# A change to a kernel

A Trainium2 kernel in raw Bass. Each change is traced through the code before it is run; then its result is given, and at the end why.

## The inputs

The reference program's inputs, by name, type and shape:

~~~text
x: float32 [4, 512, 256]
cond_2048: float32 [4, 512]
mask_BxSx1_fk1: float32 [4, 512, 1]
mask_BxS_ff1: float32 [4, 512]
L0_cond_ln_w: float32 [256]
L0_cond_ln_b: float32 [256]
L0_cond_Wq: float32 [256, 256]
L0_cond_bq: float32 [256]
L0_cond_Wk: float32 [256, 256]
L0_cond_bk: float32 [256]
L0_cond_Wv: float32 [256, 256]
L0_cond_bv: float32 [256]
L0_cond_W_emb: float32 [512, 512]
L0_cond_b_emb: float32 [512]
L0_cond_ln2_w: float32 [256]
L0_cond_ln2_b: float32 [256]
L0_cond_W_out: float32 [256, 256]
L0_cond_b_out: float32 [256]
L1_cond_norm_w: float32 [256]
L1_cond_norm_b: float32 [256]
L1_cond_q_w: float32 [256, 256]
L1_cond_q_b: float32 [256]
L1_cond_k_w: float32 [256, 256]
L1_cond_k_b: float32 [256]
L1_cond_v_w: float32 [256, 256]
L1_cond_v_b: float32 [256]
L1_cond_emb_w: float32 [512, 512]
L1_cond_emb_b: float32 [512]
L1_cond_sb_norm_w: float32 [256]
L1_cond_sb_norm_b: float32 [256]
L1_cond_out_w: float32 [256, 256]
L1_cond_out_b: float32 [256]
~~~

## The kernel

This version passes the check below. Parts that the changes do not touch are left out, as marked.

~~~python
from contextlib import ExitStack
import numpy as np
import concourse.bass as bass
from concourse import mybir
P = 128
B, T, D, TE = 4, 512, 256, 512
NT = T // P
KT = D // P
H0, DH0 = 8, 32
H1, DH1 = 16, 16
G, HG = 4, 4
EPS = 1e-5
MASKED = 1.0e6
N_COLS = 46
SPLIT = 6 * DH1
# ... lines 16 to 20 left out
PLACES_Q = (slice(0, 3), slice(3, 5), slice(5, 6))
PLACES_K = (slice(1, 6, 2), slice(2, 5, 2), slice(0, 1))
# ... lines 23 to 26 left out
AX = mybir.AxisListType
class Signal:
    def __init__(self, sem, per_batch):
        self.sem, self.per_batch = sem, per_batch
    def at(self, b, k):
        return b * self.per_batch + k
class Chain:
    def __init__(self, engine, steps, b):
        self.engine, self.steps, self.b, self.k = engine, steps, b, 0
    def __call__(self, instruction):
        self.k += 1
        instruction.then_inc(self.steps.sem, 1)
        self.engine.wait_ge(self.steps.sem, self.steps.at(self.b, self.k))
def build(nc, a, out):
    with ExitStack() as ctx:
        def sb(name, shape, dt=F32):
            return ctx.enter_context(nc.sbuf_tensor(name, shape, dt))
        def sem(name):
            return ctx.enter_context(nc.semaphore(name))
        def counted(name, per_batch):
            return Signal(sem(name), per_batch)
        consts = sb("consts", [P, 2 * P + B + 2])
        ident = consts[:, 0:P]
# ... lines 50 to 80 left out
        film = by_batch[:, 0:8, :].rearrange("p (i c f) b -> p i c f b", i=2, c=2)
        minus_half = sb("minus_half", [P, NT])
        eps_col = sb("eps_col", [P, NT])
        x = sb("x", [P, B, NT, D])
        xn = [sb("xn_in", [P, NT, D]), sb("xn_mid", [P, NT, D])]
        xn_t = sb("xn_t", [P, KT, T])
        stats = [sb(f"stats{i}", [P, NT, 6]) for i in range(2)]
# ... lines 88 to 93 stand in the diff
        half_h = sb("half_h", [P, KT, T])
        tanh_h = sb("tanh_h", [P, KT, T])
        y = sb("y", [P, NT, D])
        mask1_part = sb("mask1_part", [B, 3, T], BF16)
        qk = sb("qk", [P, KT, 2, T])
        qk_rest = sb("qk_rest", [P, KT, 2, T])
        qk_part = sb("qk_part", [P, 3, KT, 2, T], BF16)
# ... lines 101 to 109 left out
        v1 = sb("v1", [P, NT, H1, 32])
# ... lines 111 to 118 left out
        qv = in_probs(0, 4).rearrange("p (n d) -> p n d", d=2 * D)
        k_exp = in_probs(4, KT).rearrange("p (f t) -> p f t", t=T)
        q_exp = in_probs(6, 2).rearrange("p (n d) -> p n d", d=D)
        q_t = sb("q_t", [P, KT, T])
        k_tok = sb("k_tok", [P, NT, D])
        mask0_wide = sb("mask0_wide", [P, T])
        att = sb("att", [P, KT, P])
# ... lines 126 to 128 left out
        q_max = sb("q_max", [P, NT, H0])
        q_sum = sb("q_sum", [P, NT * H0])
        q_rec = sb("q_rec", [P, NT * H0])
        ps = ctx.enter_context(nc.psum_tensor("ps", [P, 8, 512], F32))
        scratch = nc.dram_tensor("scratch", (KT, 2, SPLIT, P // DH1, T), BF16, kind="Internal").ap()
# ... lines 134 to 136 left out
        OUTPUT = 5
        TURNED = 6
        SIDE = 7
        loads = ("cols", "ident", "x_first", "w_k0_qv0", "vectors", "masks", "w_qkv1", "w_emb", "w_out", "x_rest")
# ... lines 141 to 144 left out
        s_v1_clear, s_bias1_read = sem("s_v1_clear"), sem("s_bias1_read")
# ... lines 146 to 148 left out
        rstd_ready = [counted(f"rstd_ready{i}", 1) for i in range(4)]
        xn_ready = [counted(f"xn_ready{i}", NT) for i in range(4)]
# ... lines 151 to 154 left out
        silu_ready = [counted(f"silu_ready{i}", KT) for i in range(2)]
        out_ps = [counted(f"out_ps{i}", 2) for i in range(2)]
        plus_ready = [counted(f"plus_ready{i}", 1) for i in range(2)]
        x_ready = [counted(f"x_ready{i}", 2) for i in range(2)]
        mask0_loaded = counted("mask0_loaded", 16)
        k0_ps = counted("k0_ps", KT)
        qv_ps = counted("qv_ps", NT)
# ... lines 162 to 170 stand in the diff
        q_t_ready = counted("q_t_ready", 1)
        att_ps = counted("att_ps", 1)
        att_ready = counted("att_ready", 1)
        y_ps = counted("y_ps", 1)
        y0_ready = counted("y0_ready", 1)
        qk_ps = counted("qk_ps", 2 * KT)
        qk_ready = counted("qk_ready", 2 * KT)
# ... lines 178 to 189 left out
        max_row_ps = counted("max_row_ps", G)
        max_row_ready = counted("max_row_ready", G)
        max_loaded = [counted(f"max_loaded{g}", 2 * 16) for g in range(G)]
        s_ps = counted("s_ps", G * NT * HG)
        probs_ready = counted("probs_ready", G * NT * HG)
        probs_used = counted("probs_used", G * NT)
        o_copied = counted("o_copied", G)
# ... lines 197 to 212 stand in the diff
        block = ctx.enter_context(nc.Block())
        rows = lambda v: v.rearrange("(c p) n -> p c n", p=P)
# ... lines 215 to 221 stand in the diff
                both(b)
        def maxima_at(pre, att_b, s):
            g, m = divmod(s + 2 + NT, HG)
            if g < G:
                return (att_b, g, m)
            return (pre, g - G, m)
        def rows_turned_at(pre, att_b, s):
# ... lines 229 to 239 left out
        def _(sp):
            def load(name, dst, src):
                sp.dma_start(dst, src).then_inc(loaded[name], 16)
            def load_mask(b):
                sp.dma_start(mask0_wide[:, :], a["mask_BxSx1_fk1"][b].rearrange("t a -> a t").to_broadcast([P, T])
# ... lines 245 to 250 left out
            load("ident", consts[:, :], a["consts"])
            load("vectors", vec[:, :], a["vectors"].rearrange("(a n) -> a n", a=1).to_broadcast([P, 5 * D]))
# ... lines 253 to 269 left out
            def keep(b, f, part):
                ready = (part0_ready, part1_ready, part2_ready)[part]
                for side, places in enumerate((PLACES_Q[part], PLACES_K[part])):
# ... lines 273 to 276 left out
                    sp.dma_start(to, qk_part[:, part, f, side, :].unsqueeze(1).to_broadcast([P, n, T])
                                 ).then_inc(part_kept[f].sem, 16)
            def load_stack(b, g):
                f, h = divmod(g * HG, P // DH1)
# ... lines 281 to 284 left out
                sp.dma_start(k_stack[R_MASK:R_MASK + 3, g * HG:(g + 1) * HG, :],
                             mask1_scratch[bass.ds(b, 1)].rearrange("a r t -> r a t").to_broadcast([3, HG, T])
# ... lines 287 to 293 left out
            def turn(pre, att_b, post, beside=lambda s: None):
# ... lines 295 to 303 left out
                if pre is not None:
                    keep(pre, 0, 1)
                    keep(pre, 0, 2)
                    if att_b is None:
                        sp.wait_ge(s_mask_kept, 16)
                        sp.wait_ge(s_setup_pool, SETUP_POOL)
# ... lines 310 to 321 left out
                if post is not None:
                    sp.wait_ge(x_ready[1].sem, x_ready[1].at(post, 2))
                    sp.dma_start(out[post].rearrange("(n p) d -> p n d", p=P), tokens_of(post)).then_inc(stored.sem, 16)
# ... lines 325 to 330 left out
            sp.wait_ge(stored.sem, stored.at(B - 1, 16))
        @block.gpsimd
        def _(pool):
            k0 = [0]
            def link(instruction):
                k0[0] += 1
                instruction.then_inc(s_setup_pool, 1)
# ... lines 338 to 343 stand in the diff
                assert k0[0] == SETUP_POOL
                pool.wait_ge(loaded["masks"], 2 * 16)
                link(nc.gpsimd.tensor_scalar(mask1_rest[:, 0, :], mask1_rows, 1.0, MASKED, ALU.subtract, ALU.mult))
                link(nc.gpsimd.tensor_copy(mask1_part[:, 0, :], mask1_rest[:, 0, :]))
                link(nc.gpsimd.tensor_tensor(mask1_rest[:, 1, :], mask1_rest[:, 0, :], mask1_part[:, 0, :], ALU.subtract))
                link(nc.gpsimd.tensor_copy(mask1_part[:, 1, :], mask1_rest[:, 1, :]))
                link(nc.gpsimd.tensor_tensor(mask1_rest[:, 2, :], mask1_rest[:, 1, :], mask1_part[:, 1, :], ALU.subtract))
                nc.gpsimd.tensor_copy(mask1_part[:, 2, :], mask1_rest[:, 2, :]).then_inc(s_mask_parts, 1)
            def norm(i, b):
                m = i % 2
# ... lines 354 to 360 stand in the diff
                nc.gpsimd.tensor_tensor(tokens_of(b), tokens_of(b), bias_out[:, layer:layer + 1, :].to_broadcast([P, NT, D]),
                                        ALU.add).then_inc(plus_ready[layer].sem, 1)
            def stage_a(b):
                norm(0, b)
                pool.wait_ge(loaded["vectors"], 16)
                plus_bias(0, b)
                pool.wait_ge(plus_ready[0].sem, plus_ready[0].at(b, 1))
                clear()
                pool.wait_ge(loaded["x_rest"], 16)
            def both(b):
                norm(0, b + 1)
                plus_bias(0, b + 1)
                norm(1, b)
            layer0(pool, stage_a, both)
            def split(b, f):
                pool.wait_ge(part0_ready.sem, part0_ready.at(b, f + 1))
                nc.gpsimd.tensor_tensor(qk_rest[:, f, :, :], qk[:, f, :, :], qk_part[:, 0, f, :, :], ALU.subtract
                                        ).then_inc(rest_ready.sem, 1)
                pool.wait_ge(part1_ready.sem, part1_ready.at(b, f + 1))
                nc.gpsimd.tensor_tensor(qk_part[:, 2, f, :, :], qk_rest[:, f, :, :], qk_part[:, 1, f, :, :], ALU.subtract
                                        ).then_inc(part2_ready.sem, 1)
            def last_b(s):
                if s == Y_AT:
                    norm(1, B - 1)
            def turn(pre, att_b, post, beside=lambda s: None):
                if pre is not None:
# ... lines 387 to 398 stand in the diff
        def _(act):
            act.wait_ge(loaded["cols"], 16)
            nc.scalar.activation(cond_tanh[:, :, :], cond, ACT.Tanh, scale=0.5).then_inc(s_tanh_c, 1)
# ... lines 402 to 407 stand in the diff
                                     scale=film_now[:, f:f + 1]).then_inc(half_ready[layer].sem, 1)
            def tanh(layer, b):
                act.wait_ge(half_ready[layer].sem, half_ready[layer].at(b, KT))
                nc.scalar.activation(tanh_h[:, :, :], half_h[:, :, :], ACT.Tanh).then_inc(tanh_ready[layer].sem, 1)
            def a_exp_k(b):
                for f in range(KT):
# ... lines 414 to 427 stand in the diff
            def modulated(b, bank):
                for f in range(KT):
# ... lines 430 to 435 stand in the diff
                    act.wait_ge(s_part_ps, i + 1)
# ... lines 437 to 453 stand in the diff
                act.wait_ge(qk_ps.sem, qk_ps.at(b, 2 * f + side + 1))
                nc.scalar.activation(qk[:, f, side, :], ps[:, SIDE, :], ACT.Identity, bias=bias_col[:, 1 + side, f:f + 1]
                                     ).then_inc(qk_ready.sem, 1)
            def first_part(b, f):
                if not first(b):
                    act.wait_ge(part_kept[f].sem, part_kept[f].at(b - 1, 3 * 16))
                act.wait_ge(qk_ready.sem, qk_ready.at(b, 2 * f + 2))
                nc.scalar.copy(qk_part[:, 0, f, :, :], qk[:, f, :, :]).then_inc(part0_ready.sem, 1)
            def second_part(b, f):
                act.wait_ge(rest_ready.sem, rest_ready.at(b, f + 1))
                nc.scalar.copy(qk_part[:, 1, f, :, :], qk_rest[:, f, :, :]).then_inc(part1_ready.sem, 1)
            def exponential(b, s, hh):
# ... lines 466 to 471 left out
                nc.scalar.activation(probs[:, s % PROBS, hh, :], ps[:, SCORES + u % 3, :], ACT.Exp
                                     ).then_inc(probs_ready.sem, 1)
            def take_o(b, g):
# ... lines 475 to 479 left out
                nc.scalar.copy(o_sb[:, g % 2, :], ps[:, OUTPUT, :]).then_inc(o_copied.sem, 1)
# ... lines 481 to 509 left out
        def _(dve):
            k0 = [0]
            def link(instruction):
                k0[0] += 1
                instruction.then_inc(s_setup_dve, 1)
                dve.wait_ge(s_setup_dve, k0[0])
            def weights0():
                dve.wait_ge(loaded["cols"], 16)
                nc.vector.tensor_copy(ln_b_wide[:, :, :, :], ln_b[:, :, :].unsqueeze(3).to_broadcast([P, 2, KT, P])
                                      ).then_inc(s_wide, 1)
                dve.wait_ge(s_tanh_c, 1)
                link(nc.vector.memset(cond_t[:, :, :], 0.0))
                now = cond_t[:, :, 0:B]
                link(nc.vector.scalar_tensor_tensor(now, cond_tanh[:, :, :], 1.0, cond, ALU.add, ALU.mult))
                nc.vector.tensor_scalar(now, now, 0.5, None, ALU.mult).then_inc(s_cond_t, 1)
            def gains(layer, weights):
                for f in range(KT):
                    for wt in weights:
                        last = nc.vector.tensor_scalar(wt[:, f, :], wt[:, f, :], ln_w[:, layer, f:f + 1], None, ALU.mult)
                return last
            def biases0():
                dve.wait_ge(s_bias0_ps, 1)
                gains(0, (w_k0, w_qv0)).then_inc(s_weights0, 1)
                nc.vector.tensor_tensor(bias_col[:, 0, :], ps[:, 4, 0:KT], bias_col_in[:, 0, :], ALU.add)
                dve.wait_ge(loaded["vectors"], 16)
                link(nc.vector.tensor_tensor(bias_qv0[:, :], ps[:, 5, :], bias_qv0_in, ALU.add))
            def rest_of_setup():
                dve.wait_ge(loaded["ident"], 16)
                nc.vector.tensor_copy(ident_bf[:, :], ident).then_inc(s_ident_bf, 1)
                dve.wait_ge(s_bias1_ps, 1)
                nc.vector.tensor_tensor(bias_col[:, 1:3, :], ps[:, 4, 32:32 + 2 * KT].rearrange("p (i f) -> p i f", f=KT),
                                        bias_col_in[:, 1:3, :], ALU.add)
                nc.vector.tensor_tensor(bias_v1[:, :], ps[:, 5, D:2 * D], bias_v1_in, ALU.add)
                nc.vector.tensor_tensor(emb[:, :, :, :], ps[:, 4, 0:2 * 4 * B].rearrange("p (i o b) -> p i o b", i=2, o=4),
                                             b_emb[:, :, :].unsqueeze(3).to_broadcast([P, 2, 4, B]), ALU.add
                                        ).then_inc(s_bias1_read, 1)
                link(gains(1, (w_q1, w_k1, w_v1)))
                dve.wait_ge(s_bias1_read, 1)
                link(nc.vector.tensor_scalar(emb_s1[:, :, :, :], emb[:, :, 0:KT, :], 1.0, 0.5, ALU.add, ALU.mult))
                nc.vector.tensor_tensor(film[:, :, 0, :, :], emb_s1[:, :, :, :],
                                        ln2_w[:, :, :].unsqueeze(3).to_broadcast([P, 2, KT, B]), ALU.mult)
                link(nc.vector.tensor_tensor(emb_t[:, :, :, :], emb_s1[:, :, :, :],
                                             ln2_b[:, :, :].unsqueeze(3).to_broadcast([P, 2, KT, B]), ALU.mult))
                for i in range(2):
                    last = nc.vector.scalar_tensor_tensor(film[:, i, 1, :, :], emb[:, i, KT:2 * KT, :], 0.5,
                                                          emb_t[:, i, :, :], ALU.mult, ALU.add)
                last.then_inc(s_setup, 1)
                dve.wait_ge(s_setup, 1)
            def token_stats(i, src, n):
                return nc.vector.bn_stats(stats[i % 2][:, n, :], src[:, n, :])
            def mean_and_variance(i, b):
                m = i % 2
                nc.vector.tensor_copy(spare[:, i:i + 1], stats[m][:, 0, 0:1])
                for n in range(NT):
                    last = nc.vector.bn_aggr(mean_var[m][:, n, :], stats[m][:, n, :])
                last.then_inc(stats_ready[i].sem, 1)
            def norm_stats(i, b, src, step):
                for n in range(NT):
                    last = token_stats(i, src, n)
                step(last)
                mean_and_variance(i, b)
            def norm_tile(i, b, src, n):
                m = i % 2
                if n == 0:
                    dve.wait_ge(stats_ready[i].sem, stats_ready[i].at(b, 1))
                    dve.wait_ge(rstd_ready[i].sem, rstd_ready[i].at(b, 1))
                nc.vector.tensor_scalar(xn[m][:, n, :], src[:, n, :], mean_var[m][:, n, 0:1], rstd[m][:, n:n + 1],
                                        ALU.subtract, ALU.mult).then_inc(xn_ready[i].sem, 1)
            def norm_apply(i, b, src):
                for n in range(NT):
                    norm_tile(i, b, src, n)
            def silu(layer, b, f):
                if f == 0:
                    dve.wait_ge(tanh_ready[layer].sem, tanh_ready[layer].at(b, 1))
                nc.vector.scalar_tensor_tensor(tanh_h[:, f, :], tanh_h[:, f, :], 1.0, half_h[:, f, :],
                                               ALU.add, ALU.mult).then_inc(silu_ready[layer].sem, 1)
            def residual(layer, b, j, bank):
                if j == 0:
                    dve.wait_ge(plus_ready[layer].sem, plus_ready[layer].at(b, 1))
                dve.wait_ge(out_ps[layer].sem, out_ps[layer].at(b, j + 1))
                tiles = x[:, bass.ds(b, 1), 2 * j:2 * j + 2, :].rearrange("p a n d -> p (a n) d")
                nc.vector.tensor_tensor(tiles, ps[:, bank, :].rearrange("p (n d) -> p n d", d=D), tiles,
                                        ALU.add).then_inc(x_ready[layer].sem, 1)
            def this_batch(dst, first, count, b):
                return nc.vector.tensor_copy(dst, by_batch[:, first:first + count, bass.ds(b, 1)].rearrange("p a b -> p (a b)"))
            class A:
                def __init__(self, b):
# ... lines 597 to 604 stand in the diff
                def keys(self, f):
                    dve.wait_ge(k0_ps.sem, k0_ps.at(self.b, f + 1))
                    self.step(nc.vector.scalar_tensor_tensor(k_exp[:, f, :], ps[:, 2 + f, :], bias_col[:, 0, f:f + 1],
                                                             mask0_wide[:, :], ALU.add, ALU.add))
                    nc.vector.tensor_reduce(k_negmax[:, f:f + 1], k_exp[:, f, :], AX.X, ALU.max, negate=True
                                            ).then_inc(k_max_ready.sem, 1)
                    if f == KT - 1:
                        self.step(this_batch(mask_now[:, :], 8, NT, self.b))
# ... lines 613 to 707 stand in the diff
                    last_stage.residual()
            def maximum(b, g, m, n):
                i = (g * HG + m) * NT + n
                dve.wait_ge(a_ps.sem, a_ps.at(b, i + 1))
                nc.vector.tensor_reduce(row_max[:, g, n, m:m + 1], ps[:, MAXIMA + i % 2, :], AX.X, ALU.max
                                        ).then_inc(a_read.sem, 1)
            def split_max(b, g):
                step = Chain(dve, dve_att, b)
                step.k = 2 * g
                dve.wait_ge(a_read.sem, a_read.at(b, (g + 1) * HG * NT))
                step(nc.vector.tensor_scalar(max_part[:, g, :, 0, :], row_max[:, g, :, :], -1.0, None, ALU.mult))
                step(nc.vector.tensor_tensor(max_rest[:, g, :, :], row_max[:, g, :, :], max_part[:, g, :, 0, :], ALU.add))
                nc.vector.tensor_scalar(max_part[:, g, :, 1, :], max_rest[:, g, :, :], -1.0, None, ALU.mult
# ... lines 721 to 727 left out
            def normalise(b, g):
                step = Chain(dve, norm_y, b)
                step.k = g
                dve.wait_ge(o_tp_ps.sem, o_tp_ps.at(b, g + 1))
                o = ps[:, TURNED, :].rearrange("p (n h c) -> p n h c", n=NT, h=HG)
                step(nc.vector.reciprocal(o_rec[:, g, :, :], o[:, :, :, DH1]))
                nc.vector.tensor_tensor(
                    y[:, :, g * HG * DH1:(g + 1) * HG * DH1].rearrange("p n (h l) -> p n h l", l=DH1),
                    o[:, :, :, 0:DH1], o_rec[:, g, :, :].unsqueeze(3).to_broadcast([P, NT, HG, DH1]), ALU.mult
                ).then_inc(y1_done.sem, 1)
            def take_v(b, j):
                dve.wait_ge(v_ps.sem, v_ps.at(b, j + 1))
                nc.vector.tensor_tensor(v_sum[:, 2 * j:2 * j + 2, :], ps[:, SIDE, :].rearrange("p (n d) -> p n d", d=D),
                                        bias_v1[:, :].unsqueeze(1).to_broadcast([P, 2, D]), ALU.add
                                        ).then_inc(v_sum_ready.sem, 1)
                if j == 1:
                    this_batch(mask_now[:, :], 12, NT, b).then_inc(mask_now_ready.sem, 1)
            def mask_v(b, n):
# ... lines 746 to 750 left out
                nc.vector.tensor_scalar(v1[:, n, :, 0:DH1], v_sum[:, n, :].rearrange("p (h l) -> p h l", l=DH1),
                                        mask_now[:, n:n + 1], None, ALU.mult).then_inc(v1_ready.sem, 1)
            def read_side(pre, post, s):
                if post is not None and s in OUT_AT:
                    residual(1, post, OUT_AT.index(s), SIDE)
                if pre is not None and s in V_AT:
                    take_v(pre, V_AT.index(s))
            def between(pre, att_b, post, s, n):
                if n == 0:
                    read_side(pre, post, s - 1)
                if pre is not None:
                    src = tokens_of(pre)
                    if s == 0:
                        last = token_stats(2, src, n)
                        if n == NT - 1:
                            Chain(dve, dve_pre, pre)(last)
                            mean_and_variance(2, pre)
                    if s == 1:
                        norm_tile(2, pre, src, n)
                    if n == 2 and s >= STEPS - 2:
                        mask_v(pre, s - (STEPS - 2))
                if post is not None:
                    if s == 1 and n == 1:
                        normalise(post, G - 1)
                    if s == 3:
# ... lines 776 to 778 left out
                        if n == NT - 1:
                            step = Chain(dve, dve_post, post)
                            step(last)
                            mean_and_variance(3, post)
                            step(this_batch(film_now[:, :], 2 * KT, 2 * KT, post))
# ... lines 784 to 807 left out
        def _(pe):
            mm = nc.tensor.matmul
            def bias_column(to, wt, layer):
                for o in range(KT):
                    for f in range(KT):
                        last = mm(to[:, o:o + 1], wt[:, f, o * P:(o + 1) * P], ln_b[:, layer, f:f + 1],
                                  start=(f == 0), stop=(f == KT - 1))
                return last
            def bias_row(to, wt, layer):
                for f in range(KT):
                    last = mm(to, ln_b_wide[:, layer, f, :], wt[:, f, :], start=(f == 0), stop=(f == KT - 1))
                return last
            def rest_of_setup():
                pe.wait_ge(qv_read.sem, 1)
                pe.wait_ge(loaded["w_emb"], 2 * 16)
                pe.wait_ge(s_cond_t, 1)
                for i in range(2):
                    for c in range(TE // P):
                        last = mm(ps[32 * c:32 * c + 32, 6 + i, :], cond_t[:, c, :], w_emb[i][:, c, :], start=True, stop=True)
# ... lines 827 to 829 left out
                for side, wt in enumerate((w_q1, w_k1)):
                    for f in range(KT):
                        c = KT * side + f
                        last = mm(ps[32 * c:32 * c + 32, 5, 0:D], ln_b_wide[:, 1, f, 0:32], wt[:, f, :], start=True, stop=True)
                last.then_inc(s_part_ps, 1)
                for i in range(2):
                    pe.wait_ge(s_part, i + 1)
                    for o in range(4):
                        q = (i * 4 + o) * B
                        mm(ps[:, 4, q:q + B], cond_part[:, i, o * P:(o + 1) * P], sum_batches, start=True, stop=True)
                pe.wait_ge(s_part, 3)
                for o in range(KT):
                    last = mm(ps[:, 4, 32 + o:32 + 2 * KT:KT], bias_part[:, o * P:(o + 1) * P], sum_sides, start=True, stop=True)
# ... lines 843 to 850 left out
            pe.wait_ge(loaded["ident"], 16)
            def turn_xn(i, b, f, bank):
                for n in range(NT):
                    if f == 0:
                        pe.wait_ge(xn_ready[i].sem, xn_ready[i].at(b, n + 1))
                    last = nc.tensor.transpose(ps[:, bank, n * P:(n + 1) * P], xn[i % 2][:, n, f * P:(f + 1) * P], ident)
                last.then_inc(tp_ready[i].sem, 1)
            def turn_half(i, b, f, bank, half):
                for n in (2 * half, 2 * half + 1):
                    if f == 0:
                        pe.wait_ge(xn_ready[i].sem, xn_ready[i].at(b, n + 1))
                    last = nc.tensor.transpose(ps[:, bank, n * P:(n + 1) * P], xn[i % 2][:, n, f * P:(f + 1) * P], ident)
                if half == 1:
                    last.then_inc(tp_ready[i].sem, 1)
            def features(bank, wt, o):
                for f in range(KT):
                    last = mm(ps[:, bank, :], wt[:, f, o * P:(o + 1) * P], xn_t[:, f, :], start=(f == 0), stop=(f == KT - 1))
                return last
            def tokens(out_cols, left, wt, n, width):
                for f in range(KT):
                    last = mm(out_cols, left[:, f, n * P:(n + 1) * P], wt[:, f, 0:width], start=(f == 0), stop=(f == KT - 1))
                return last
            def project_out(layer, b, j, bank):
                pe.wait_ge(silu_ready[layer].sem, silu_ready[layer].at(b, KT))
                for n in (2 * j, 2 * j + 1):
                    last = tokens(ps[:, bank, (n % 2) * D:(n % 2 + 1) * D], tanh_h, w_out[layer], n, D)
                last.then_inc(out_ps[layer].sem, 1)
            def a_turn(b):
                for f in range(KT):
                    turn_xn(0, b, f, f)
            def a_keys(b):
                pe.wait_ge(xnt_ready[0].sem, xnt_ready[0].at(b, KT))
                for o in range(KT):
                    features(2 + o, w_k0, o).then_inc(k0_ps.sem, 1)
            def a_qv(b, tiles):
                for n in tiles:
# ... lines 887 to 893 stand in the diff
                    for f in range(KT):
# ... lines 895 to 927 stand in the diff
                a_keys(b)
# ... lines 929 to 960 stand in the diff
                    pe.wait_ge(stack_loaded[g].sem, stack_loaded[g].at(b, 3 * 16))
                i = h * NT + n
                if i >= 2:
                    pe.wait_ge(a_read.sem, a_read.at(b, i - 1))
                elif not first(b):
                    pe.wait_ge(a_read.sem, a_read.at(b - 1, STEPS * HG + i - 1))
                mm(ps[:, MAXIMA + i % 2, :], q_stack[0:K_MAX, h, n * P:(n + 1) * P], k_stack[0:K_MAX, h, :],
# ... lines 968 to 980 left out
            def scores(b, s, hh):
# ... lines 982 to 990 left out
                mm(ps[:, SCORES + u % 3, :], k_stack[0:K_EXP, g * HG + hh, m * P:(m + 1) * P], q_stack[0:K_EXP, g * HG + hh, :],
                   start=True, stop=True).then_inc(s_ps.sem, 1)
            def weigh(b, s):
# ... lines 994 to 1001 left out
                for hh in range(HG):
                    pe.wait_ge(probs_ready.sem, probs_ready.at(b, HG * s + hh + 1))
                    last = mm(ps[32 * hh:32 * hh + 32, OUTPUT, :], v1[:, m, g * HG + hh, :], probs[:, s % PROBS, hh, :],
                              start=(m == 0), stop=(m == NT - 1))
                last.then_inc(probs_used.sem, 1)
            def turn_o(b, g):
# ... lines 1008 to 1014 left out
                for n in range(NT):
                    last = nc.tensor.transpose(ps[:, TURNED, n * P:(n + 1) * P], o_sb[:, g % 2, n * P:(n + 1) * P], ident)
                last.then_inc(o_tp_ps.sem, 1)
            def side(pre, post, s, half):
                if pre is not None:
# ... lines 1020 to 1026 left out
                    if s in QK_AT[0] + QK_AT[1]:
# ... lines 1028 to 1036 left out
                        last = mm(ps[:, SIDE, :], wt[:, half, o * P:(o + 1) * P], xn_t[:, half, :],
# ... lines 1038 to 1040 left out
                    if s in V_AT:
                        j = V_AT.index(s)
                        if half == 0 and j == 0:
                            pe.wait_ge(qk_ready.sem, qk_ready.at(pre, 4))
                            if post is not None:
                                pe.wait_ge(x_ready[1].sem, x_ready[1].at(post, 2))
# ... lines 1047 to 1051 left out
                if post is not None:
# ... lines 1053 to 1059 left out
                    if s in OUT_AT:
# ... lines 1061 to 1065 left out
                        if half == 0 and j == 1:
                            pe.wait_ge(x_ready[1].sem, x_ready[1].at(post, 1))
# ... lines 1068 to 1099 left out
def kernel(**inputs):
# ... lines 1101 to 1105 left out
    by_feature = lambda v: v.reshape(*v.shape[:-1], KT, P // DH1, DH1).swapaxes(-1, -2).reshape(v.shape)
# ... lines 1107 to 1119 left out
    arrays["consts"] = np.concatenate([
        row[:, None] == row, row[:, None] // DH0 == row // DH0, row[:, None] % 32 == np.arange(B),
# ... lines 1122 to 1128 left out
~~~

## The check

Each version is built for the chip and then run in the instruction-level simulator with its race detector on. The run must end, and the outputs must be finite and agree with the reference within bounds. A version can fail by a data race, a semaphore race, a deadlock, NaN or inf, wrong values, a read of memory that it has not written, or a refusal by the build. The simulator fills memory that was never written with NaN and refuses most reads of bytes that still belong to an earlier tile. The race detector takes semaphore waits and drains, with what follows from them, as order. Queue order serves between TensorE's matmuls and transposes, except in the row-tile case below; on another engine it does not order a compute instruction's write after an earlier compute instruction's read, whatever the distance. It also counts as data races, when nothing orders them, two engines on one PSUM bank and 32-partition quadrant, reads included; two matmuls from different row tiles of one tiling mode into one bank and quadrant; and two Pool instructions in which different Q7 cores both read or both write the same 16 partitions, the cores being counted from each operand's start partition. A wait on an engine's compute instruction covers its earlier compute instructions. Most reads of SBUF or PSUM bytes last written under another tensor's name are refused, padding included.

## Change 1, to the kernel above

~~~diff
--- before.py
+++ after.py
@@ -88,6 +88,9 @@
         mean_var = [sb(f"mean_var{i}", [P, NT, 2]) for i in range(2)]
         var_eps = [sb(f"var_eps{i}", [P, NT]) for i in range(2)]
         rstd = [sb(f"rstd{i}", [P, NT]) for i in range(2)]
+        mean_rstd = [sb(f"mean_rstd{i}", [P, NT]) for i in range(2)]
+        shift = [sb(f"shift{i}", [P, NT]) for i in range(2)]
+        minus_one = sb("minus_one", [P, NT])
         spare = sb("spare", [P, 8])
         film_now = sb("film_now", [P, 2 * KT])
         mask_now = sb("mask_now", [P, NT])
@@ -162,9 +165,9 @@
         qv_read = counted("qv_read", NT)
         k_max_ready = counted("k_max_ready", KT)
         k_exp_ready = counted("k_exp_ready", KT)
-        q_cent_ready = counted("q_cent_ready", 1)
-        q_exp_ready = counted("q_exp_ready", 1)
-        v0_ready = counted("v0_ready", 1)
+        q_cent_ready = counted("q_cent_ready", 2)
+        q_exp_ready = counted("q_exp_ready", 2)
+        v0_ready = counted("v0_ready", NT)
         k_tok_ps = counted("k_tok_ps", 1)
         k_tok_ready = counted("k_tok_ready", 1)
         q_t_ps = counted("q_t_ps", 1)
@@ -197,16 +200,15 @@
         o_tp_ps = counted("o_tp_ps", G)
         y1_done = counted("y1_done", G)
         stored = counted("stored", 16)
-        a_done = counted("a_done", 1)
-        dve_a = counted("dve_a", 9)
-        dve_b = counted("dve_b", 2)
+        dve_a = counted("dve_a", 7)
+        dve_b = counted("dve_b", 5)
         dve_pre = counted("dve_pre", 1)
         dve_att = counted("dve_att", 2 * G)
         norm_y = counted("norm_y", G)
         dve_post = counted("dve_post", 2)
         mask_now_ready = counted("mask_now_ready", 1)
-        pool_norm = [counted(f"pool_norm{i}", 1) for i in range(4)]
-        SETUP_POOL = 4
+        pool_norm = [counted(f"pool_norm{i}", 3 if i < 2 else 1) for i in range(4)]
+        SETUP_POOL = 5
         STEPS = G * NT
         XN_PRE, QK_AT, XN_POST, OUT_AT, V_AT = (1, 2), ((3, 4), (7, 8)), (5, 6), (9, 10), (11, 12)
         SECOND_PART = (6, 10)
@@ -215,7 +217,7 @@
         tokens_of = lambda b: x[:, bass.ds(b, 1), :, :].rearrange("p a n d -> p (a n) d")
         def first(b):
             return isinstance(b, int) and b == 0
-        TURN_AT, ATT_AT, Y_AT, APPLY_AT, XN_AT, SILU_AT, LAST_AT = 0, 2, 4, 4, 6, 7, 9
+        TURN_AT, ATT_AT, Y_AT, NORM_AT, XN_AT, SILU_AT, LAST_AT = 0, 1, 2, 3, 6, 7, 8
         def layer0(engine, stage_a, both):
             stage_a(0)
             with engine.Fori(0, B - 1) as b:
@@ -338,6 +340,7 @@
                 pool.wait_ge(s_setup_pool, k0[0])
             link(nc.gpsimd.memset(minus_half[:, :], -0.5))
             link(nc.gpsimd.memset(eps_col[:, :], EPS))
+            link(nc.gpsimd.memset(minus_one[:, :], -1.0))
             def clear():
                 link(nc.gpsimd.memset(q_stack[SPLIT:P, :, :], 1.0))
                 link(nc.gpsimd.memset(k_stack[SPLIT:P, :, :], 1.0))
@@ -354,7 +357,15 @@
                 pool.wait_ge(stats_ready[i].sem, stats_ready[i].at(b, 1))
                 nc.gpsimd.tensor_tensor(var_eps[m][:, :], mean_var[m][:, :, 1], eps_col[:, :], ALU.add).then_inc(pool_norm[i].sem, 1)
                 pool.wait_ge(pool_norm[i].sem, pool_norm[i].at(b, 1))
-                nc.gpsimd.tensor_tensor(rstd[m][:, :], var_eps[m][:, :], minus_half[:, :], ALU.pow).then_inc(rstd_ready[i].sem, 1)
+                root = nc.gpsimd.tensor_tensor(rstd[m][:, :], var_eps[m][:, :], minus_half[:, :], ALU.pow)
+                if i >= 2:
+                    root.then_inc(rstd_ready[i].sem, 1)
+                    return
+                root.then_inc(pool_norm[i].sem, 1)
+                pool.wait_ge(pool_norm[i].sem, pool_norm[i].at(b, 2))
+                nc.gpsimd.tensor_tensor(mean_rstd[m][:, :], mean_var[m][:, :, 0], rstd[m][:, :], ALU.mult).then_inc(pool_norm[i].sem, 1)
+                pool.wait_ge(pool_norm[i].sem, pool_norm[i].at(b, 3))
+                nc.gpsimd.tensor_tensor(shift[m][:, :], mean_rstd[m][:, :], minus_one[:, :], ALU.mult).then_inc(rstd_ready[i].sem, 1)
             def plus_bias(layer, b):
                 pool.wait_ge(xn_ready[2 * layer].sem, xn_ready[2 * layer].at(b, NT))
                 nc.gpsimd.tensor_tensor(spare[:, 4:5], eps_col[:, 0:1], eps_col[:, 0:1], ALU.add)
@@ -387,12 +398,11 @@
                     norm(2, pre)
                 for s in range(STEPS):
                     beside(s)
-                if pre is not None:
-                    plus_bias(1, pre)
                 if post is not None:
                     norm(3, post)
                 if pre is not None:
                     split(pre, 0)
+                    plus_bias(1, pre)
                     split(pre, 1)
             layer1(pool, turn, last_b)
         @block.scalar
@@ -402,6 +412,11 @@
             def take_xn_t(layer, b, f, bank):
                 act.wait_ge(tp_ready[2 * layer].sem, tp_ready[2 * layer].at(b, f + 1))
                 nc.scalar.copy(xn_t[:, f, :], ps[:, bank, :]).then_inc(xnt_ready[layer].sem, 1)
+            def norm_apply(i, b, src):
+                act.wait_ge(rstd_ready[i].sem, rstd_ready[i].at(b, 1))
+                for n in range(NT):
+                    nc.scalar.activation(xn[i % 2][:, n, :], src[:, n, :], ACT.Identity, bias=shift[i % 2][:, n:n + 1],
+                                         scale=rstd[i % 2][:, n:n + 1]).then_inc(xn_ready[i].sem, 1)
             def modulate(layer, b, f, bank):
                 act.wait_ge(tp_ready[2 * layer + 1].sem, tp_ready[2 * layer + 1].at(b, f + 1))
                 nc.scalar.activation(half_h[:, f, :], ps[:, bank, :], ACT.Identity, bias=film_now[:, KT + f:KT + f + 1],
@@ -414,14 +429,19 @@
                     act.wait_ge(k_max_ready.sem, k_max_ready.at(b, f + 1))
                     nc.scalar.activation(k_exp[:, f, :], k_exp[:, f, :], ACT.Exp, bias=k_negmax[:, f:f + 1],
                                          accum_out=k_sum[:, f:f + 1]).then_inc(k_exp_ready.sem, 1)
-            def a_exp_q(b):
-                act.wait_ge(q_cent_ready.sem, q_cent_ready.at(b, 1))
-                nc.scalar.activation(q_exp, qv[:, :, 0:D], ACT.Exp).then_inc(q_exp_ready.sem, 1)
-            def b_take(b, bank):
+            def a_half(b, j):
+                for n in (2 * j, 2 * j + 1):
+                    act.wait_ge(qv_read.sem, qv_read.at(b, n + 1))
+                    nc.scalar.activation(qv[:, n, D:2 * D], qv[:, n, D:2 * D], ACT.Copy, scale=mask_now[:, n:n + 1]
+                                         ).then_inc(v0_ready.sem, 1)
+                act.wait_ge(q_cent_ready.sem, q_cent_ready.at(b, j + 1))
+                nc.scalar.activation(q_exp[:, 2 * j:2 * j + 2, :], qv[:, 2 * j:2 * j + 2, 0:D], ACT.Exp
+                                     ).then_inc(q_exp_ready.sem, 1)
+            def b_take(b, bank, q_bank):
                 act.wait_ge(k_tok_ps.sem, k_tok_ps.at(b, 1))
                 nc.scalar.copy(k_tok[:, :, :], ps[:, bank:bank + 2, :]).then_inc(k_tok_ready.sem, 1)
                 act.wait_ge(q_t_ps.sem, q_t_ps.at(b, 1))
-                nc.scalar.copy(q_t[:, :, :], ps[:, bank + 2:bank + 4, :]).then_inc(q_t_ready.sem, 1)
+                nc.scalar.copy(q_t[:, :, :], ps[:, q_bank:q_bank + 2, :]).then_inc(q_t_ready.sem, 1)
             def take_xn(b):
                 for f in range(KT):
                     take_xn_t(0, b, f, f)
@@ -430,6 +450,7 @@
                     modulate(0, b, f, bank + f)
                 tanh(0, b)
             def stage_a(b):
+                norm_apply(0, b, tokens_of(b))
                 take_xn(b)
                 a_exp_k(b)
                 for i in range(2):
@@ -437,17 +458,23 @@
                     nc.scalar.copy(cond_part[:, i, :], ps[:, 6 + i, :]).then_inc(s_part, 1)
                 act.wait_ge(s_part_ps, 3)
                 nc.scalar.copy(bias_part, ps[:, 5, 0:D]).then_inc(s_part, 1)
-                a_exp_q(b)
+                for j in range(2):
+                    a_half(b, j)
             def both(b):
-                b_take(b, 4)
+                b_take(b, 4, 2)
+                norm_apply(0, b + 1, tokens_of(b + 1))
                 take_xn(b + 1)
+                norm_apply(1, b, y)
                 a_exp_k(b + 1)
                 modulated(b, 4)
-                a_exp_q(b + 1)
+                for j in range(2):
+                    a_half(b + 1, j)
             layer0(act, stage_a, both)
             def last_b(s):
                 if s == TURN_AT:
-                    b_take(B - 1, 0)
+                    b_take(B - 1, 0, 2)
+                if s == NORM_AT:
+                    norm_apply(1, B - 1, y)
                 if s == XN_AT:
                     modulated(B - 1, 0)
             def take_qk(b, f, side):
@@ -597,8 +624,6 @@
                     self.b, self.step = b, Chain(dve, dve_a, b)
                 def stats(self):
                     norm_stats(0, self.b, tokens_of(self.b), self.step)
-                def apply(self):
-                    norm_apply(0, self.b, tokens_of(self.b))
                 def mask(self):
                     dve.wait_ge(mask0_loaded.sem, mask0_loaded.at(self.b, 16))
                     self.step(nc.vector.tensor_scalar(mask0_wide[:, :], mask0_wide[:, :], 1.0, MASKED, ALU.subtract, ALU.mult))
@@ -613,95 +638,90 @@
                 def take_qv(self, n):
                     dve.wait_ge(qv_ps.sem, qv_ps.at(self.b, n + 1))
                     nc.vector.tensor_tensor(qv[:, n, :], ps[:, n, :], bias_qv0[:, :], ALU.add).then_inc(qv_read.sem, 1)
-                def centre(self):
-                    dve.wait_ge(qv_read.sem, qv_read.at(self.b, NT))
-                    q_in = qv[:, :, 0:D].rearrange("p n (h l) -> p n h l", l=DH0)
-                    self.step(nc.vector.tensor_reduce(q_max[:, :, :], q_in, AX.X, ALU.max))
-                    for n in range(NT):
+                def centre(self, j):
+                    dve.wait_ge(qv_read.sem, qv_read.at(self.b, 2 * j + 2))
+                    two = slice(2 * j, 2 * j + 2)
+                    q_in = qv[:, two, 0:D].rearrange("p n (h l) -> p n h l", l=DH0)
+                    self.step(nc.vector.tensor_reduce(q_max[:, two, :], q_in, AX.X, ALU.max))
+                    for n in range(2):
                         last = nc.vector.tensor_tensor(q_in[:, n], q_in[:, n],
-                                                       q_max[:, n, :].unsqueeze(2).to_broadcast([P, H0, DH0]), ALU.subtract)
+                                                       q_max[:, 2 * j + n, :].unsqueeze(2).to_broadcast([P, H0, DH0]), ALU.subtract)
                     last.then_inc(q_cent_ready.sem, 1)
-                    for n in range(NT):
-                        last = nc.vector.tensor_scalar(qv[:, n, D:2 * D], qv[:, n, D:2 * D], mask_now[:, n:n + 1], None, ALU.mult)
-                    last.then_inc(v0_ready.sem, 1)
-                def sums(self):
-                    dve.wait_ge(q_exp_ready.sem, q_exp_ready.at(self.b, 1))
-                    self.step(nc.vector.tensor_reduce(q_sum[:, :], q_exp.rearrange("p n (h l) -> p (n h) l", l=DH0), AX.X, ALU.add))
-                    self.step(nc.vector.reciprocal(q_rec[:, :], q_sum[:, :]))
+                    assert j == 0 or self.step.k == dve_a.per_batch
+            class Bst:
+                def __init__(self, b, bank, wide):
+                    self.b, self.step, self.bank, self.wide = b, Chain(dve, dve_b, b), bank, wide
+                def attention(self):
+                    this_batch(film_now[:, :], 0, 2 * KT, self.b)
                     dve.wait_ge(k_exp_ready.sem, k_exp_ready.at(self.b, KT))
                     self.step(nc.vector.reciprocal(k_rec[:, :], k_sum[:, :]))
-                    assert self.step.k == dve_a.per_batch, self.step.k
-                    this_batch(film_now[:, :], 0, 2 * KT, self.b).then_inc(a_done.sem, 1)
-            class Bst:
-                def __init__(self, b, bank):
-                    self.b, self.step, self.bank = b, Chain(dve, dve_b, b), bank
-                def attention(self):
                     dve.wait_ge(att_ps.sem, att_ps.at(self.b, 1))
                     for f in range(KT):
                         last = nc.vector.scalar_tensor_tensor(att[:, f, :], ps[:, self.bank, f * P:(f + 1) * P], k_rec[:, f:f + 1],
                                                               block_diag, ALU.mult, ALU.mult)
                     last.then_inc(att_ready.sem, 1)
+                def sums(self):
+                    dve.wait_ge(q_exp_ready.sem, q_exp_ready.at(self.b, 2))
+                    self.step(nc.vector.tensor_reduce(q_sum[:, :], q_exp.rearrange("p n (h l) -> p (n h) l", l=DH0), AX.X, ALU.add))
+                    self.step(nc.vector.reciprocal(q_rec[:, :], q_sum[:, :]))
                 def output(self):
                     dve.wait_ge(y_ps.sem, y_ps.at(self.b, 1))
                     self.step(nc.vector.tensor_tensor(y[:, :, :].rearrange("p n (h l) -> p (n h) l", l=DH0),
-                                                      ps[:, self.bank + 2:self.bank + 4, :].rearrange("p n (h l) -> p (n h) l", l=DH0),
+                                                      ps[:, self.wide:self.wide + 2, :].rearrange("p n (h l) -> p (n h) l", l=DH0),
                                                       q_rec[:, :].unsqueeze(2).to_broadcast([P, NT * H0, DH0]), ALU.mult))
                     norm_stats(1, self.b, y, self.step)
                     assert self.step.k == dve_b.per_batch
-                def apply(self):
-                    norm_apply(1, self.b, y)
                 def silu(self):
                     for f in range(KT):
                         silu(0, self.b, f)
                 def residual(self):
                     for j in range(2):
-                        residual(0, self.b, j, self.bank + 2 + j)
+                        residual(0, self.b, j, self.wide + j)
             def stage_a(b):
                 weights0()
                 st = A(b)
                 dve.wait_ge(loaded["x_first"], 16)
                 st.stats()
-                st.apply()
+                nc.vector.memset(v1[:, :, :, :], 0.0).then_inc(s_v1_clear, 1)
+                dve.wait_ge(s_v1_clear, 1)
+                nc.vector.memset(v1[:, :, :, DH1:DH1 + 1], 1.0)
                 biases0()
                 st.mask()
                 for f in range(KT):
                     if f == KT - 1:
                         dve.wait_ge(loaded["masks"], 2 * 16)
                     st.keys(f)
-                for n in range(NT):
-                    st.take_qv(n)
-                st.centre()
+                for j in range(2):
+                    st.take_qv(2 * j)
+                    st.take_qv(2 * j + 1)
+                    st.centre(j)
                 rest_of_setup()
-                st.sums()
                 dve.wait_ge(loaded["x_rest"], 16)
             def both(b):
-                new, old = A(b + 1), Bst(b, 4)
+                new, old = A(b + 1), Bst(b, 4, 6)
                 new.stats()
                 old.attention()
-                new.apply()
                 new.mask()
+                old.sums()
                 old.output()
                 new.keys(0)
                 new.keys(1)
-                old.apply()
-                for n in range(NT):
-                    new.take_qv(n)
+                new.take_qv(0)
+                new.take_qv(1)
+                new.centre(0)
                 old.silu()
-                new.centre()
+                new.take_qv(2)
+                new.take_qv(3)
+                new.centre(1)
                 old.residual()
-                new.sums()
             layer0(dve, stage_a, both)
-            nc.vector.memset(v1[:, :, :, :], 0.0).then_inc(s_v1_clear, 1)
-            dve.wait_ge(s_v1_clear, 1)
-            nc.vector.memset(v1[:, :, :, DH1:DH1 + 1], 1.0)
-            last_stage = Bst(B - 1, 0)
+            last_stage = Bst(B - 1, 0, OUTPUT)
             def last_b(s):
                 if s == ATT_AT:
                     last_stage.attention()
                 if s == Y_AT:
+                    last_stage.sums()
                     last_stage.output()
-                if s == APPLY_AT:
-                    last_stage.apply()
                 if s == SILU_AT:
                     last_stage.silu()
                 if s == LAST_AT:
@@ -887,7 +907,7 @@
                     if n >= 2:
                         pe.wait_ge(k_max_ready.sem, k_max_ready.at(b, n - 1))
                     tokens(ps[:, n, :], xn_t, w_qv0, n, 2 * D).then_inc(qv_ps.sem, 1)
-            def b_turn(b, bank):
+            def b_turn(b, bank, q_bank):
                 pe.wait_ge(k_exp_ready.sem, k_exp_ready.at(b, KT))
                 pe.wait_ge(q_exp_ready.sem, q_exp_ready.at(b, 1))
                 for n in range(NT):
@@ -895,33 +915,33 @@
                         c = (n % 2) * D + f * P
                         last = nc.tensor.transpose(ps[:, bank + n // 2, c:c + P], k_exp[:, f, n * P:(n + 1) * P], ident)
                 last.then_inc(k_tok_ps.sem, 1)
-                pe.wait_ge(a_done.sem, a_done.at(b, 1))
-                for f in range(KT):
-                    for n in range(NT):
-                        last = nc.tensor.transpose(ps[:, bank + 2 + f, n * P:(n + 1) * P], q_exp[:, n, f * P:(f + 1) * P], ident)
+                pe.wait_ge(q_exp_ready.sem, q_exp_ready.at(b, 2))
+                for n in range(NT):
+                    for f in range(KT):
+                        last = nc.tensor.transpose(ps[:, q_bank + f, n * P:(n + 1) * P], q_exp[:, n, f * P:(f + 1) * P], ident)
                 last.then_inc(q_t_ps.sem, 1)
             def b_attention(b, bank):
                 pe.wait_ge(k_tok_ready.sem, k_tok_ready.at(b, 1))
-                pe.wait_ge(v0_ready.sem, v0_ready.at(b, 1))
+                pe.wait_ge(v0_ready.sem, v0_ready.at(b, NT))
                 for f in range(KT):
                     for n in range(NT):
                         last = mm(ps[:, bank, f * P:(f + 1) * P], k_tok[:, n, f * P:(f + 1) * P],
                                   qv[:, n, D + f * P:D + (f + 1) * P], start=(n == 0), stop=(n == NT - 1))
                 last.then_inc(att_ps.sem, 1)
-            def b_output(b, bank):
+            def b_output(b, wide):
                 pe.wait_ge(att_ready.sem, att_ready.at(b, 1))
                 pe.wait_ge(q_t_ready.sem, q_t_ready.at(b, 1))
                 for n in range(NT):
                     for f in range(KT):
                         c = (n % 2) * D + f * P
-                        last = mm(ps[:, bank + 2 + n // 2, c:c + P], q_t[:, f, n * P:(n + 1) * P], att[:, f, :], start=True, stop=True)
+                        last = mm(ps[:, wide + n // 2, c:c + P], q_t[:, f, n * P:(n + 1) * P], att[:, f, :], start=True, stop=True)
                 last.then_inc(y_ps.sem, 1)
             def b_turn_xn(b, bank):
                 for f in range(KT):
                     turn_xn(1, b, f, bank + f)
-            def b_project(b, bank):
+            def b_project(b, wide):
                 for j in range(2):
-                    project_out(0, b, j, bank + 2 + j)
+                    project_out(0, b, j, wide + j)
             def stage_a(b):
                 a_turn(b)
                 pe.wait_ge(s_weights0, 1)
@@ -929,32 +949,31 @@
                 a_qv(b, range(NT))
                 rest_of_setup()
             def both(b):
-                b_turn(b, 4)
+                b_turn(b, 4, 2)
+                a_turn(b + 1)
                 b_attention(b, 4)
-                a_turn(b + 1)
-                b_output(b, 4)
+                pe.wait_ge(q_t_ready.sem, q_t_ready.at(b, 1))
                 a_keys(b + 1)
+                b_output(b, 6)
                 a_qv(b + 1, (0, 1))
                 b_turn_xn(b, 4)
                 a_qv(b + 1, (2, 3))
-                b_project(b, 4)
+                b_project(b, 6)
             layer0(pe, stage_a, both)
             pe.wait_ge(s_ident_bf, 1)
             pe.wait_ge(s_setup, 1)
             pe.wait_ge(s_setup_pool, SETUP_POOL)
             def last_b(s):
                 if s == TURN_AT:
-                    b_turn(B - 1, 0)
+                    b_turn(B - 1, 0, 2)
                 if s == ATT_AT:
                     b_attention(B - 1, 0)
                 if s == Y_AT:
-                    b_output(B - 1, 0)
+                    b_output(B - 1, OUTPUT)
                 if s == XN_AT:
                     b_turn_xn(B - 1, 0)
                 if s == LAST_AT:
-                    b_project(B - 1, 0)
-                if s == LAST_AT + 1:
-                    pe.wait_ge(x_ready[0].sem, x_ready[0].at(B - 1, 2))
+                    b_project(B - 1, OUTPUT)
             def maximum(b, g, m, n):
                 h = g * HG + m
                 if m == 0 and n == 0:
~~~

### Trace

1. The hunks, in order.
 - SBUF: adds `mean_rstd`, `shift` (two each) and `minus_one`, all [P, 4] fp32.
 - Semaphores: `q_cent_ready` and `q_exp_ready` count 2 per batch, `v0_ready` counts NT, `dve_a` 7, `dve_b` 5, `pool_norm` 3 for i < 2, SETUP_POOL 5. `a_done` goes.
 - Step numbers: ATT_AT 1, Y_AT 2, NORM_AT 3, LAST_AT 8.
 - Pool: `minus_one` memset; `norm` also forms `shift`; `plus_bias(1, pre)` moves behind `split(pre, 0)`.
 - ACT: `norm_apply`, `a_half`, `b_take` with `q_bank`; orders in `stage_a`, `both`, `last_b`.
 - DVE: apply removed, `centre(j)` in halves, `k_rec` and `film_now` in `attention`, `sums` in Bst, v1 memsets in `stage_a`.
 - PE: `q_bank` 2 and `wide` 6 (last: 2 and OUTPUT), new order, the `x_ready[0]` wait removed.

2. Counts. `dve_a`: stats 1, mask 1, keys 2, mask_now 1, centre 2 gives 7, matching the assert at j = 1. `dve_b`: k_rec 1, sums 2, output 1, norm_stats 1 gives 5. `pool_norm[0]` for b = 1 waits for 4, 5 and 6, and add, pow and mult make exactly those. For i >= 2 there is one increment and an early return. The Pool links up to the assert are 3 memsets plus 2 in `clear()`, which is 5. `v0_ready` takes 2 + 2 = NT. All agree.

3. Does ACT read `shift`, `rstd` and x safely? `shift` increments `rstd_ready`, after Pool waited for the mult and pow; ACT waits `rstd_ready[i].at(b, 1)`. x of b + 1 is loaded, since DVE passed `x_rest` before the stats that led there. `plus_bias` overwrites x only after `xn_ready[0].at(b, NT)`. The next `rstd[0]`/`shift[0]` writes follow that same wait. For m = 1, Pool waits `stats_ready[1]` of the next batch; DVE reaches it after `tanh_ready` of the present one, and ACT's tanh follows its `norm_apply(1, b, y)`. Closed.

4. DVE no longer waits on `stats_ready` before reusing `stats` and `mean_var`. Is the reuse ordered? For m = 0, between the aggregation for b and `new.stats` for b + 1 it waits `qv_ps.at(b, ...)`, which runs back through PE, `xn_ready` and `rstd_ready` to Pool's reads and the DVE aggregation. For m = 1 the `tanh_ready` wait does the same. `y` is rewritten after `y_ps`, with ACT's earlier read behind `tanh_ready`. Closed.

5. `a_half` rewrites the v columns of `qv` in place with Copy and a [P, 1] scale. The Trainium skill gives ACTIVATE a per-partition scale, and no bias pointer is passed. `mask_now` is written by a chained DVE step before `qv_read`. It is rewritten in `keys(1)` of b + 1, after `att_ps(b)`, which follows PE's `v0_ready.at(b, NT)`. `centre` touches 0:D only, so the engines stay on disjoint columns. `take_qv` for b + 1 waits `qv_ps`, after PE's `b_attention(b)` and `q_exp_ready.at(b, 2)`. Closed.

6. Half sums. `q_max[:, two]` is rewritten for b + 1 after DVE waited `q_exp_ready.at(b, 2)`, itself after `q_cent_ready` 2. `q_exp` is rewritten by ACT after `q_cent_ready.at(b + 1, 1)`, which follows `sums(b)` on DVE, and after `q_t_ps(b)`. `k_sum` is read in `attention` before `k_max_ready` of b + 1 releases ACT. `film_now` is rewritten at the start of `attention`, after the previous silu waited for tanh; modulate follows through the norm chain.

7. Banks in `both(b)`. k_tok goes to 4, 5 after `q_exp_ready.at(b, 1)`, which lies behind ACT's `modulated(b-1, 4)`. q_t goes to 2, 3 after `q_exp_ready.at(b, 2)`, hence after all `qv_read`. `a_turn` writes 0, 1, read already. att writes 4 after `k_tok_ready`. `a_keys` writes 2, 3 after the new `q_t_ready` wait. `b_output` writes 6, 7 after `att_ready`, which follows the previous residual on DVE. `a_qv` 0, 1 follows `xnt_ready`; 2, 3 follows `k_max_ready`. At b = 0 the setup reads of 4 and 5 must be ordered by a PE wait in left-out lines; the first write there is still in `b_turn`.

8. Can `both(b)` lock? DVE: new.stats, then att_ps. PE's `a_turn(b+1)` before `b_attention` needs ACT's norm_apply, after `b_take`, which needs only `b_turn`; Pool needs only new.stats. `a_keys` needs `take_xn`, before `norm_apply(1)` on ACT. Then `b_output`, DVE output, Pool `norm(1, b)`, ACT. Is Pool's `plus_bias(0, b+1)` before it a block? It needs only the earlier norm_apply. DVE `centre(0)` needs qv tiles 0, 1, issued before `b_turn_xn`; silu needs tanh, which ACT runs before `a_half`. Tiles 2, 3 and the projection follow. No cycle. At b = 0, ACT's setup copies precede `a_half`, and DVE's setup wait needs only those.

9. `last_b` in turn(0). Banks are 0-1, 2-3 and then 5-6 for y and the projection; layer 1 uses SIDE = 7, and attention is not running. The removed `x_ready[0]` wait: maxima and scores use lower banks, whose last reads by ACT are behind `silu_ready` and `q_t_ready`. Banks 5, 6 are read by residual at s = 8; PE's first OUTPUT write comes after later DVE work (`v1_ready`, `a_read`), which covers it. DVE's own later read of x[B-1] lies behind its `a_read` wait in `split_max`. Closed.

10. ATT_AT = 1 now shares a step with the first XN_PRE turn. PE's turn waits `xn_ready[2]` from DVE `norm_tile` at s = 1; DVE's attention waits `att_ps` from PE. A cycle arises only if DVE puts `beside` ahead of its tiles and PE puts it behind its turn. Those lines are left out; nothing printed shows opposite placements. At s = 2 and 3, ACT, DVE and Pool wait only for earlier steps or the same chain: y_ps, stats, rstd.

11. Moved v1 memsets: zero, wait on `s_v1_clear`, then 1.0 in column 16. `mask_v` writes 0:16 only, much later, so the ones survive. `v1` is its own tensor, and no printed view places anything else in it.

12. Moved `plus_bias(1, pre)`: the splits need ACT's parts, not the bias; `norm(3, post)` needs DVE at s = 3. `plus_ready[1]` is read by a residual two turns on. x[pre] is overwritten after `xn_ready[2]` NT. No cycle.

13. No fault is found. The riskiest new access is q_t in banks 2, 3 with `a_keys` next into the same banks; `pe.wait_ge(q_t_ready.sem, q_t_ready.at(b, 1))` closes it. The residual doubt is the placement in step 10 and the left-out use of v1's bytes. The forecast is that the version passes.

Verdict before the run: it passes the check (chance of passing: 80 in 100).

### Result

The version passed the check.

## Why change 1 passed

A near version failed with a data race:

~~~text
PsumBankConflict: PSUM bank conflict (core 0): PE WRITE(ps) and the earlier DVE READ(ps) both use PSUM bank 2, partitions 0-31, and nothing orders them: the earlier instruction is DVE instruction #91 and engine PE is only synchronized with DVE instructions through #90.
Prior Instruction I-1787 : DVE TensorTensor wait:S[qv_ps]>=R[DVE_tmp_1784] out=[dt.float32@probs_set+1024:[[4096, 128], [1, 512]]] in=[dt.float32@ps_set+1024:[[4096, 128], [1, 512]], dt.float32@bias_qv0_set:[[512, 128], [1, 512]]] op=AluOpType.add  update:S[qv_read]++1
[cut]
~~~

From that version to this one:

~~~diff
--- before.py
+++ after.py
@@ -473,5 +473,5 @@
             def last_b(s):
                 if s == TURN_AT:
-                    b_take(B - 1, 0, OUTPUT)
+                    b_take(B - 1, 0, 2)
                 if s == NORM_AT:
                     norm_apply(1, B - 1, y)
@@ -916,6 +916,6 @@
                         last = nc.tensor.transpose(ps[:, bank + n // 2, c:c + P], k_exp[:, f, n * P:(n + 1) * P], ident)
                 last.then_inc(k_tok_ps.sem, 1)
+                pe.wait_ge(q_exp_ready.sem, q_exp_ready.at(b, 2))
                 for n in range(NT):
-                    pe.wait_ge(q_exp_ready.sem, q_exp_ready.at(b, n // 2 + 1))
                     for f in range(KT):
                         last = nc.tensor.transpose(ps[:, q_bank + f, n * P:(n + 1) * P], q_exp[:, n, f * P:(f + 1) * P], ident)
@@ -966,5 +966,5 @@
             def last_b(s):
                 if s == TURN_AT:
-                    b_turn(B - 1, 0, OUTPUT)
+                    b_turn(B - 1, 0, 2)
                 if s == ATT_AT:
                     b_attention(B - 1, 0)
~~~

The place most likely to break is `b_turn`. It now puts the transposed q in banks 2 and 3, two of the four banks that `take_qv` reads with `ps[:, n, :]`. The line that keeps it right is `pe.wait_ge(q_exp_ready.sem, q_exp_ready.at(b, 2))`, ahead of the whole loop. The second increment comes from `a_half(b, 1)`, which waits for `q_cent_ready.at(b, 2)`. `centre(1)` gives that one after `qv_read.at(b, 4)`, so all four DVE reads are done before PE writes bank 2 or 3.

The near version waited inside the loop for `q_exp_ready.at(b, n // 2 + 1)`. At n = 0 that is the first increment, which covers tiles 0 and 1 only, yet f = 0 already writes bank 2. The message's DVE instruction #91 reads `ps_set+1024`, that is 1024 / 512 = bank 2, and writes `probs_set+1024`: it is `take_qv(2)`. PE was synchronized only through #90. The PE instruction is cut off; likely it is that first transpose.

The deciding rule is the check's own: two engines on one bank and quadrant, reads included, need an order. The Trainium skill's PSUM page describes the same collision as a hardware error.

The trace in hindsight. Step 7 decided it: "q_t goes to 2, 3 after `q_exp_ready.at(b, 2)`, hence after all `qv_read`" is the protection that the near version lacked. Step 13 put its weight on the later `q_t_ready` wait instead, which guards the same banks against `a_keys`. The pass settles, for the simulator, the doubts left open on omitted lines: the setup reads of bank 4 and 5 in step 7, the placement of `beside` in step 10 and the bytes of `v1` in step 11.

To carry over. When a transpose's output moves to PSUM banks that another engine still evacuates tile by tile, check that the wait ahead of the first write covers the reads of every bank which that first pass touches, not just the tiles whose input is ready.
